# A change to a kernel

A Trainium2 kernel in raw Bass. Each change is traced through the code before it is run; then its result is given, and at the end why.

## The inputs

From the reference program:

~~~python
kernel_name = 'mk_lm_tower_d1_tok_ids256_r4_c5d1f5'
~~~

The reference program's inputs, by name, type and shape:

~~~text
x: int32 [2, 2048]
L0_tok_a_n: float32 [50257, 64]
L0_tok_b_n: float32 [50257, 64]
L0_tok_rule_transform: float32 [100, 64, 64]
L0_tok_token_rules: int32 [50257]
L0_tok_proj_w: float32 [64, 64]
L0_tok_proj_b: float32 [64]
L0_attn_key_matrices: float32 [8, 64, 64]
L0_attn_query_matrices: float32 [8, 64, 64]
L0_attn_value_in_matrices: float32 [8, 64, 64]
L0_attn_value_out_matrices: float32 [8, 64, 64]
L0_ffn_Wq_pk: float32 [64, 512]
L0_ffn_pk_keys: float32 [2, 64, 8, 32]
L0_ffn_Wq: float32 [64, 512]
L0_ffn_keys_table: float32 [32768, 64]
L0_ffn_values_table: float32 [32768, 64]
L0_ffn_Wo: float32 [512, 64]
~~~

## The kernel

This version passes the check below. Parts that the changes do not touch are left out, as marked.

~~~python
import math
from contextlib import ExitStack
import numpy as np
import concourse.bass as bass
from concourse import mybir
F32 = mybir.dt.float32
BF16 = mybir.dt.bfloat16
I32 = mybir.dt.int32
U32 = mybir.dt.uint32
ALU = mybir.AluOpType
ACT = mybir.ActivationFunctionType
AX = mybir.AxisListType.X
P = 128
BANK = 512
BLK = BANK // P
EPS = 1e-5
LOWEST = -3.0e38
TOPK = 16
# ... lines 19 to 25 left out
def staircase():
    runs, at = [], 0
# ... lines 28 to 35 left out
def lm_block(nc, x, a_n, b_n, rule_transform, token_rules, proj_w, proj_b, key_m, query_m, vin_m,
             vout_m, wq_pk, pk_keys, wq, keys_table, values_table, wo, out):
    NB, S = x.shape
    T = S // P
    VOCAB, D = a_n.shape
    H = key_m.shape[0]
    PAIRS = H // 2
    NRULES = rule_transform.shape[0]
    RC = NRULES // 2
    MG = 5
    RG = RC // MG
    NKEYS = pk_keys.shape[1]
    ROWS = keys_table.shape[0]
    HROWS = ROWS // H
    NP = 2 * H
    RUNS, NC = staircase()
    SLOTS = 4
    EQH = 2
    LEAD = 3
    RING = LEAD + 1
# ... lines 56 to 87 stand in the diff
    n_chunks = lambda t: (t + BLK) // BLK
    first_chunk, first_head, CHUNKS = {}, {}, 0
    for n, at in enumerate(order):
        first_chunk[at], first_head[at] = CHUNKS, n * H
        CHUNKS += H * n_chunks(at[1])
    with ExitStack() as ctx:
        def sb(name, shape, dt=F32):
            return ctx.enter_context(nc.sbuf_tensor(name, shape, dt))
# ... lines 96 to 98 left out
        v2 = sb("v2", [P, T, H, D + 1])
        x1T = sb("x1T", [P, S])
        x1 = sb("x1", [P, T, D + 1])
        e_a = sb("e_a", [P, 2, GT, D])
        e_b = sb("e_b", [P, 2, GT, D])
        quotient = sb("quotient", [P, T])
        rule_of = sb("rule_of", [P, T])
        ids = sb("ids", [P, T], I32)
        rule_i = sb("rule_i", [P, 2, GT], I32)
        rules = sb("rules", [P, RC, D])
        M1 = sb("M1", [P, H * D])
# ... lines 110 to 112 left out
        Wq = sb("Wq", [P, H * D])
        projT = sb("projT", [P, 2 * D])
        projb = sb("projb", [P, 1])
        ident = sb("ident", [P, P])
        ident_bf = sb("ident_bf", [P, P], BF16)
        mask = sb("mask", [P, P], BF16)
        half = sb("half", [P, 1])
        head_row = sb("head_row", [P, H, TOPK])
        place = sb("place", [P, NC])
        freq = sb("freq", [P, D])
        angular = sb("angular", [P, D])
        fT = sb("fT", [P, P])
        base2 = sb("base2", [P, P])
        rule_row = sb("rule_row", [P, P])
        masked = sb("masked", [P, 2, MG, P])
        h0 = sb("h0", [P, D])
        hT = sb("hT", [D, P])
        h1 = sb("h1", [P, RING, D])
        stats = sb("stats", [P, 6])
        meanvar = sb("meanvar", [P, 2])
        rs = sb("rs", [P, 4])
        xd = sb("xd", [P, 2, D])
        x2T = sb("x2T", [P, P])
        qT2 = sb("qT2", [P, RING, PAIRS, P])
        q1 = sb("q1", [P, H, P])
        q2 = sb("q2", [P, H, P])
        work = sb("work", [P, EQH * TOPK * NC])
        sv = sb("sv", [P, NP, TOPK])
        si = sb("si", [P, NP, TOPK], U32)
        jrow = sb("jrow", [P, H, TOPK])
        cand = sb("cand", [P, H, NC])
        cand_row = sb("cand_row", [P, H, NC])
        fv = sb("fv", [P, H, TOPK])
        fpos = sb("fpos", [P, H, TOPK], U32)
        fcode = sb("fcode", [P, H, TOPK])
        wsum = sb("wsum", [P, H])
        weight = sb("weight", [P, RING, H, TOPK])
        row_u = sb("row_u", [P, RING, H * TOPK], U32)
        G = sb("G", [P, SLOTS, TOPK, 2 * D])
# ... lines 152 to 154 left out
        probsT = sb("probsT", [P, 2, BANK])
        mx = sb("mx", [P, 2, 4])
        nmax = sb("nmax", [P, H])
        rec = sb("rec", [P, 2])
# ... lines 159 to 165 stand in the diff
        rawK, rawQ, rawVin, rawVout, rawWpk, rawPk, rawProj = (raw(n, 512) for n in range(7))
        KT, QT, VinT = (k2T[0:D, 2, n * 512:(n + 1) * 512] for n in range(3))
        WpkT = k2T[:, 2, 1536:1536 + 256].rearrange("p (c e) -> p c e", e=D)
        pkD = k2T[:, 3, 0:1024].rearrange("p (c k) -> p c k", c=4)
        s_wload = sem("weights_loaded"); s_table = sem("table_merged"); s_rules = sem("rules_loaded")
        s_const = sem("constants_made"); s_zero = sem("zeros_made"); s_cleared = sem("cleared"); s_pool = sem("pool_step")
        s_wT = sem("weights_transposed"); s_wTs = sem("weights_transposed_in_sbuf")
# ... lines 173 to 175 left out
        s_angle = sem("angles"); s_trig = sem("sin_cos"); s_four = sem("fourier_ready")
        s_fT = sem("fourier_transposed"); s_fTs = sem("fourier_transposed_in_sbuf")
        s_base = sem("base_and_rule"); s_bases = sem("base_and_rule_in_sbuf")
        s_mask = sem("masked_ready"); s_ruled = sem("masked_used");
        s_xd = sem("x1_ready"); s_xT = sem("x1_transposed"); s_xTs = sem("x1T_in_sbuf")
        s_q1 = sem("q1"); s_q1s = sem("q1_in_sbuf")
        s_qk = sem("scores_ready"); s_max = sem("max_ready"); s_exp = sem("probs_ready")
        s_tr = sem("probs_transposed"); s_pt = sem("probsT_in_sbuf"); s_pv = sem("pv_done")
        s_zTs = sem("zT_in_sbuf"); s_y = sem("head_projected"); s_acc = sem("head_added")
        s_hTs = sem("hT_in_sbuf"); s_h0 = sem("h0_ready")
        s_q2p = sem("q2_padded")
        s_h = sem("residual_added")
        s_x2 = sem("x2_ready"); s_x2T = sem("x2_transposed"); s_x2Ts = sem("x2T_in_sbuf")
        s_sim = sem("pk_scores"); s_sims = sem("pk_scores_in_sbuf")
        s_q2 = sem("q2"); s_q2s = sem("q2_in_sbuf")
        s_fd = sem("final_less_max"); s_fe = sem("final_exp")
        s_row = sem("rows_chosen")
# ... lines 193 to 197 left out
        with nc.Block() as setup:
            @setup.sync
            def _(sp):
                def load(dst, src):
                    sp.dma_start(dst, src).then_inc(s_wload, 16)
# ... lines 203 to 218 left out
            def _(pool):
                steps = [0]
                def step(ins):
# ... lines 222 to 231 left out
                step(nc.gpsimd.memset(half[0:D, :], 0.0))
                nc.gpsimd.iota(head_row[:], pattern=[[HROWS, H], [0, TOPK]], base=0, channel_multiplier=0,
                               allow_small_or_imprecise_dtypes=True)
                nc.gpsimd.iota(place[:], pattern=[[1, NC]], base=0, channel_multiplier=0,
                               allow_small_or_imprecise_dtypes=True)
                step(nc.gpsimd.iota(freq[:], pattern=[[1, D]], base=1, channel_multiplier=0,
                               allow_small_or_imprecise_dtypes=True))
                step(nc.gpsimd.tensor_scalar(place[:], place[:], float(CODE), None, ALU.mult))
                nc.gpsimd.memset(half[D:P, :], -1.0).then_inc(s_const, 1)
            @setup.scalar
            def _(act):
                act.dma_start(kv_table[:, 0:D], keys_table).then_inc(s_table, 16)
                act.dma_start(kv_table[:, D:2 * D], values_table).then_inc(s_table, 16)
                act.wait_ge(s_wT, 1)
                act.wait_ge(s_zero, 1)
                for dst, src in ((KT, SB[0]), (QT, SB[1]), (VinT, SB[2])):
                    nc.scalar.copy(dst, src[0:D, :])
                nc.scalar.copy(WpkT, SB[3][:, 0:256].rearrange("p (c e) -> p c e", e=D))
                for c in range(4):
                    for r in range(4):
# ... lines 252 to 258 stand in the diff
                nc.scalar.copy(WX1[0:D, :, 0:D], SB[1][0:D, :].rearrange("p (n e) -> p n e", e=D))
                for n in range(2):
                    last = nc.scalar.copy(A[0:D, n * 512:(n + 1) * 512], SB[2 + n][0:D, :])
                last.then_inc(s_wPs, 1)
            @setup.tensor
            def _(pe):
                pe.wait_ge(s_wload, 16 * 11)
                pe.wait_ge(s_const, 1)
                i64 = ident[0:D, 0:D]
                for n in range(H):
                    c = slice(n * D, (n + 1) * D)
                    nc.tensor.transpose(SB[0][0:D, c], rawK[:, c], i64)
                    nc.tensor.transpose(SB[1][0:D, c], rawQ[:, c], i64)
                    nc.tensor.transpose(SB[2][0:D, c], rawVin[:, c], i64)
# ... lines 273 to 279 stand in the diff
                    nc.tensor.matmul(SB[0][0:D, c], KT[:, c], QT[:, c], start=True, stop=True)
                    nc.tensor.matmul(SB[1][0:D, c], VinT[:, c], rawVout[:, c], start=True, stop=True)
                for c in range(4):
                    last = nc.tensor.matmul(SB[2 + c // 2][0:D, (c % 2) * 256:(c % 2 + 1) * 256], WpkT[:, c, :],
# ... lines 284 to 288 left out
            def _(dve):
                for zero in (M1[D:P, :], A[D:P, :], Wq[D:P, :], projT[D:P, :], fT[D:P, :], q1[:], q2[:], WX1[:], WX2[:]):
# ... lines 291 to 296 left out
                nc.vector.memset(x1[:, :, D:D + 1], 1.0)
                nc.vector.memset(v2[:, :, :, D:D + 1], 1.0)
        def batch(b):
            with nc.Block() as block:
                @block.sync
                def _(sp):
# ... lines 303 to 306 left out
                    for t in range(T):
                        sp.wait_ge(s_h, order.index((2, t)) + 1)
                        sp.dma_start(out_tiles[bass.ds(b, 1), t, :, :].rearrange("o p e -> p (o e)"),
                                     obuf[:, t % 2, :]).then_inc(s_out[t % 2], 16)
                    for n in range(2):
                        sp.wait_ge(s_out[n], 16 * T // 2)
                @block.gpsimd
                def _(pool):
                    def embedding(g):
                        if g >= 2:
                            pool.wait_ge(s_fT, GT * (g - 1))
                        for j in range(GT):
                            t = g * GT + j
                            at = bass.IndirectOffsetOnAxis(ap=ids[:, t:t + 1].bitcast(U32), axis=0)
                            e = g % 2
                            pool.indirect_dma_start(e_a[:, e, j, :], None, a_n, at).then_inc(s_emb[e], 16)
                            pool.indirect_dma_start(e_b[:, e, j, :], None, b_n, at).then_inc(s_emb[e], 16)
                            pool.indirect_dma_start(rule_i[:, e, j:j + 1], None, token_rules.unsqueeze(1), at).then_inc(s_emb[e], 16)
# ... lines 325 to 328 left out
                    for t in range(T):
# ... lines 330 to 332 left out
                        pool.wait_ge(s_row, t + 1)
                        for h in range(H):
# ... lines 335 to 337 left out
                            for r in range(TOPK):
                                c = h * TOPK + r
                                pool.indirect_dma_start(
                                    G[:, n % SLOTS, r, :], None, kv_table,
                                    bass.IndirectOffsetOnAxis(ap=row_u[:, t % RING, c:c + 1], axis=0),
                                ).then_inc(s_g[n % SLOTS], 16)
                    for e in range(2):
                        pool.wait_ge(s_emb[e], 16 * 3 * T // 2)
                    for slot in range(SLOTS):
                        pool.wait_ge(s_g[slot], 16 * TOPK * len(range(slot, T * H, SLOTS)))
                    nc.gpsimd.dma_reset(batch_sems)
                @block.scalar
                def _(act):
                    def attention(att, t):
                        g0, n0, n = first_chunk[att, t], first_head[att, t], n_chunks(t)
                        widths = [min(BLK, t + 1 - BLK * c) * P for c in range(n)]
                        total = H * n
                        def copy_probsT(k):
                            g, width = g0 + k, widths[k % n]
# ... lines 357 to 363 stand in the diff
                                act.wait_ge(s_y, n0 + h - 1)
                            nc.scalar.copy(zT[:, h % 2, :], VB[h % 2][0:D + 1, 0:P]).then_inc(s_zTs, 1)
                        def new_keys(k):
                            if att == 2 and k < total and k % (2 * n) == 0:
                                copy_pair(t, k // (2 * n), g0 + k)
                        for k in range(min(4, total)):
                            new_keys(k)
                        for k in range(total + 2):
# ... lines 372 to 377 stand in the diff
                                nc.scalar.activation(probs[:, g % 4, 0:widths[c]], SB[g % 4][:, 0:widths[c]], ACT.Exp,
                                                     bias=nmax[:, h:h + 1]).then_inc(s_exp, 1)
                            new_keys(k + 4)
                            if 1 <= k <= total:
                                copy_probsT(k - 1)
                            if k >= 2 and (k - 1) % n == 0:
                                copy_zT((k - 1) // n - 1)
                    def copy_pair(t, c, g):
                        act.wait_ge(s_comb, t * H + 2 * c + 2)
                        hs = slice(2 * c, 2 * c + 2)
                        nc.scalar.copy(k_rows[:, c * P:(c + 1) * P].rearrange("p (h f) -> p h f", f=D),
                                       kv[:, hs, 0:D]).then_inc(s_ks, 1)
                        nc.scalar.copy(v2[:, t, hs, 0:D], kv[:, hs, D:2 * D]).then_inc(s_vs, 1)
                        act.wait_ge(s_kT, t * PAIRS + c + 1)
                        nc.scalar.copy(k2T[:, c, t * P:(t + 1) * P], SB[g % 4][:, 0:P]).then_inc(s_kTs, 1)
# ... lines 393 to 419 stand in the diff
                        for n in range(2):
# ... lines 421 to 431 stand in the diff
                            rows = slice(r * D, (r + 1) * D)
                            last = nc.scalar.copy(q2[rows, r:H:2, :], qT2[rows, t % RING, :, :])
                        last.then_inc(s_q2p, 1)
                        attention(2, t)
# ... lines 436 to 441 stand in the diff
                            back(t)
                @block.tensor
                def _(pe):
                    def attention(att, t):
                        g0, n0, n = first_chunk[att, t], first_head[att, t], n_chunks(t)
                        blocks = [min(BLK, t + 1 - BLK * c) for c in range(n)]
                        total = H * n
                        def scores(k):
# ... lines 450 to 452 left out
                            if att == 2 and k % (2 * n) == 0:
                                pair = h // 2
                                pe.wait_ge(s_ks, t * PAIRS + pair + 1)
                                nc.tensor.transpose(SB[g % 4][:, 0:P], k_rows[:, pair * P:(pair + 1) * P],
                                                    ident[:]).then_inc(s_kT, 1)
                                pe.wait_ge(s_vs, t * PAIRS + pair + 1)
                                pe.wait_ge(s_kTs, t * PAIRS + pair + 1)
                            keys = slice(c * BANK, c * BANK + blocks[c] * P)
                            q = (q1 if att == 1 else q2)[:, h, :]
                            k_all = x1T[:, keys] if att == 1 else k2T[:, h // 2, keys]
                            diagonal = c == n - 1
                            last = nc.tensor.matmul(SB[g % 4][:, 0:blocks[c] * P], q, k_all, start=True, stop=not diagonal)
                            if diagonal:
                                last = nc.tensor.matmul(SB[g % 4][:, (blocks[c] - 1) * P:blocks[c] * P], ident_bf[:],
                                                        mask[:], start=False, stop=True)
                            last.then_inc(s_qk, 1)
# ... lines 469 to 478 stand in the diff
                            h, c, g = k // n, k % n, g0 + k
                            pe.wait_ge(s_pt, g + 1)
                            if c == 0 and n0 + h >= 2:
                                pe.wait_ge(s_acc, n0 + h - 1)
                            for j in range(blocks[c]):
                                at = c * BLK + j
                                v = x1[:, at, :] if att == 1 else v2[:, at, h, :]
                                last = nc.tensor.matmul(VB[h % 2][0:D + 1, 0:P], v, probsT[:, g % 2, j * P:(j + 1) * P],
                                                        start=at == 0, stop=at == t)
                            last.then_inc(s_pv, 1)
                        def project(h):
                            pe.wait_ge(s_zTs, n0 + h + 1)
                            nc.tensor.matmul(VB[h % 2][:, 0:D + 1], zT[:, h % 2, :], (WX1 if att == 1 else WX2)[:, h, :],
                                             start=True, stop=True).then_inc(s_y, 1)
                        for k in range(min(4, total)):
# ... lines 494 to 499 stand in the diff
                            if 1 <= k <= total:
                                weigh_values(k - 1)
# ... lines 502 to 542 stand in the diff
                        pe.wait_ge(s_q2s, done)
                    def back(t):
# ... lines 545 to 551 stand in the diff
                @block.vector
                def _(dve):
                    steps = [0]
                    def link(ins):
                        steps[0] += 1
                        ins.then_inc(s_dve, 1)
                        dve.wait_ge(s_dve, steps[0])
                    V = nc.vector
                    def divide_ids():
                        f, qa, qb, r = (work[:, n * T:(n + 1) * T] for n in range(4))
                        r0 = quotient[:]
                        inv = float(np.float32(1.0) / np.float32(VOCAB))
                        hi, lo = float(VOCAB // 256 * 256), float(VOCAB % 256)
                        dve.wait_ge(s_ids, 16)
                        link(V.tensor_copy(f, ids[:]))
                        link(V.tensor_scalar(r0, f, inv, None, ALU.mult))
                        link(V.tensor_scalar(qa.bitcast(I32), r0.bitcast(I32), -4096, None, ALU.bitwise_and))
                        link(V.tensor_tensor(qb, r0, qa, ALU.subtract))
                        link(V.scalar_tensor_tensor(r, qa, -hi, f, ALU.mult, ALU.add))
                        link(V.scalar_tensor_tensor(r, qa, -lo, r, ALU.mult, ALU.add))
# ... lines 572 to 575 left out
                    def embed(g):
                        shape = [P, GT, D]
# ... lines 578 to 586 left out
                        V.tensor_scalar(cs, cs, -1.0, math.pi / 2, ALU.mult, ALU.add).then_inc(s_angle, 1)
                        dve.wait_ge(s_trig, g + 1)
                        dve.wait_ge(s_emb[g % 2], 16 * 3 * GT * (g // 2 + 1))
# ... lines 590 to 593 left out
                        V.tensor_tensor(a, a, bb, ALU.add).then_inc(s_four, 1)
                    def layernorm_scale(src):
                        v, y, u = rs[:, 0:1], rs[:, 1:2], rs[:, 2:3]
                        link(V.bn_stats(stats[:], src))
                        link(V.bn_aggr(meanvar[:], stats[:]))
                        link(V.tensor_scalar(v, meanvar[:, 1:2], EPS, None, ALU.add))
                        link(V.tensor_scalar(u.bitcast(I32), v.bitcast(I32), 1, None, ALU.logical_shift_right))
                        link(V.tensor_scalar(y.bitcast(I32), u.bitcast(I32), -1.0, float(RSQRT_SEED), ALU.mult, ALU.add))
                        for _ in range(3):
                            link(V.tensor_scalar(u, y, y, v, ALU.mult, ALU.mult))
                            link(V.tensor_scalar(u, u, -0.5, 1.5, ALU.mult, ALU.add))
                            link(V.tensor_tensor(y, y, u, ALU.mult))
                    def combine_at(stage, tile, place):
                        for t, h in heads_at.get((stage, tile, place), ()):
                            n = t * H + h
                            slot = n % SLOTS
                            uses = len(range(slot, T * H, SLOTS))
                            if t:
                                dve.wait_ge(s_ks, (t - 1) * PAIRS + h // 2 + 1)
                                dve.wait_ge(s_vs, (t - 1) * PAIRS + h // 2 + 1)
                            dve.wait_ge(s_g[slot], 256 * (n // SLOTS + 1))
                            w = weight[:, t % RING, h, :]
                            acc = kv[:, h, :]
                            for r in range(TOPK):
                                if r == 0:
                                    last = V.tensor_scalar(acc, G[:, slot, 0, :], w[:, 0:1], None, ALU.mult)
                                else:
                                    link(last)
                                    last = V.scalar_tensor_tensor(acc, G[:, slot, r, :], w[:, r:r + 1], acc, ALU.mult, ALU.add)
                            last.then_inc(s_comb, 1)
                    def attention(att, t):
                        g0, n0, n = first_chunk[att, t], first_head[att, t], n_chunks(t)
                        widths = [min(BLK, t + 1 - BLK * c) * P for c in range(n)]
                        before, total = (h0[:], h1[:, t % RING, :]) if att == 1 else (h1[:, t % RING, :], obuf[:, t % 2, :])
                        def add(h):
                            dve.wait_ge(s_y, n0 + h + 1)
                            y = VB[h % 2]
                            link(V.reciprocal(rec[:, h % 2:h % 2 + 1], y[:, D:D + 1]))
                            last = V.scalar_tensor_tensor(total, y[:, 0:D], rec[:, h % 2:h % 2 + 1],
                                                          total if h else before, ALU.mult, ALU.add)
# ... lines 634 to 640 stand in the diff
                                    dve.wait_ge(s_qk, g + 1)
                                    dst = nmax[:, h:h + 1] if n == 1 else mx[:, h % 2, c:c + 1]
                                    last = V.tensor_reduce(dst, SB[g % 4][:, 0:widths[c]], AX, ALU.max, negate=n == 1)
                                if n > 1:
                                    link(last)
                                    last = V.tensor_reduce(nmax[:, h:h + 1], mx[:, h % 2, 0:n], AX, ALU.max, negate=True)
                                last.then_inc(s_max, 1)
# ... lines 648 to 724 stand in the diff
                        attention(2, t)
                    divide_ids()
# ... lines 727 to 732 stand in the diff
                            back(t)
        with nc.Fori(0, NB) as b:
            batch(b)
# ... lines 736 to 740 left out
def kernel(**inputs):
# ... lines 742 to 747 left out
    for name in _INS:
        a = _np.ascontiguousarray(inputs[name])
        arrays[f"in_{name}"] = a
        args.append(nc.dram_tensor(f"in_{name}", a.shape, _mybir.dt.from_np(a.dtype), kind="ExternalInput").ap())
# ... lines 752 to 756 left out
~~~

## The check

Each version is built for the chip and then run in the instruction-level simulator with its race detector on. The run must end, and the outputs must be finite and agree with the reference within bounds. A version can fail by a data race, a semaphore race, a deadlock, NaN or inf, wrong values, a read of memory that it has not written, or a refusal by the build. The simulator fills memory that was never written with NaN and refuses most reads of bytes that still belong to an earlier tile.

## Change 1, to the kernel above

~~~diff
--- before.py
+++ after.py
@@ -56,32 +56,35 @@
     GT = 4
     CODE = 2 * ROWS
     assert CODE * NC < 2**24
+    RS = RG // 5
+    assert H == 8 and RG == 5 * RS and H // EQH == 4
     assert D == 64 and NKEYS == D and NRULES % (2 * MG) == 0
     kv_table = nc.dram_tensor("kv_table", [ROWS, 2 * D], F32, kind="Internal").ap()
-    plan = []
+    plan = [("embed", 0), ("rows", 0)]
     def plan_front(t):
         if t < T:
-            if t % GT == 0:
-                plan.append(("embed", t // GT))
+            if (t + 1) % GT == 0 and t + 1 < T:
+                plan.append(("embed", (t + 1) // GT))
             plan.append(("front", t))
     for t in range(LEAD):
         plan_front(t)
+        plan.append(("choice", t))
     for t in range(T):
         if t:
             plan.append(("back", t - 1))
         plan_front(t + LEAD)
     plan.append(("back", T - 1))
+    chosen_in_back = lambda t: t + LEAD if t + LEAD < T else None
     heads_at = {}
     for t in range(T):
         if t == 0:
-            places = [("front", LEAD, p) for p in ("normed", 0, 2, 4, 6, "added", "parts", "rows")]
+            places = [("front", LEAD - 1, h) for h in (1, 3, 5, 7)] + [("front", LEAD, h) for h in (1, 3, 5, 7)]
         elif t + LEAD < T:
-            places = ([("back", t - 1, p) for p in (0, 2, 4, 6)] +
-                      [("front", t + LEAD, p) for p in ('normed', 2, 6, 'parts')])
+            places = [("back", t - 1, h) for h in (1, 3, 5, 7)] + [("front", t + LEAD, h) for h in (1, 3, 5, 7)]
         elif t < T - 1:
-            places = [("back", t - 1, p) for p in (0, 1, 2, 3, 4, 5, 6, 7)]
+            places = [("back", t - 1, h) for h in range(H)]
         else:
-            places = [("back", t - 1, p) for p in (0, 2, 4, 6)] + [("back", t, p) for p in (4, 4, 6, 6)]
+            places = [("back", t - 1, h) for h in (1, 3, 5, 7)] + [("back", t, h) for h in (4, 4, 6, 6)]
         for h in range(H):
             heads_at.setdefault(places[h], []).append((t, h))
     order = [(1 if what == "front" else 2, t) for what, t in plan if what in ("front", "back")]
@@ -159,7 +162,7 @@
         zT = sb("zT", [D + 1, 2, P])
         obuf = sb("obuf", [P, 2, D])
         bank = [ctx.enter_context(nc.psum_tensor(f"bank{i}", [P, BANK], F32)) for i in range(8)]
-        SB, TB, VB = bank[0:4], bank[4:6], bank[6:8]
+        SB, TB, VB, FB = bank[0:4], bank[4], bank[5:7], bank[7]
         trig = masked[:].rearrange("p a b c -> p (a b c)")[:, 0:4 * GT * D].rearrange("p (n t f) -> p n t f", n=4, f=D)
         scores_pk = work[:, 0:NP * NKEYS].rearrange("p (n k) -> p n k", k=NKEYS)
         raw = lambda n, width: k2T[0:D, n // 4, (n % 4) * 512:(n % 4) * 512 + width]
@@ -252,7 +255,7 @@
                         nc.scalar.copy(pkD[32 * r:32 * r + 32, c, D * r:D * r + D],
                                        SB[3][32 * r:32 * r + 32, 256 + D * c:256 + D * c + D])
                 for r in range(2):
-                    last = nc.scalar.copy(projT[0:D, r * D:(r + 1) * D], TB[0][0:D, 0:D])
+                    last = nc.scalar.copy(projT[0:D, r * D:(r + 1) * D], TB[0:D, 0:D])
                 last.then_inc(s_wTs, 1)
                 act.wait_ge(s_wP, 1)
                 nc.scalar.copy(M1[0:D, :], SB[0][0:D, :])
@@ -273,7 +276,7 @@
                 for c in range(4):
                     nc.tensor.transpose(SB[3][:, c * D:(c + 1) * D], rawWpk[:, c * P:(c + 1) * P], i64)
                     nc.tensor.transpose(SB[3][:, 256 + c * D:256 + (c + 1) * D], rawPk[:, c * P:(c + 1) * P], i64)
-                nc.tensor.transpose(TB[0][0:D, 0:D], rawProj[:, 0:D], i64).then_inc(s_wT, 1)
+                nc.tensor.transpose(TB[0:D, 0:D], rawProj[:, 0:D], i64).then_inc(s_wT, 1)
                 pe.wait_ge(s_wTs, 1)
                 for n in range(H):
                     c = slice(n * D, (n + 1) * D)
@@ -357,7 +360,7 @@
                             act.wait_ge(s_tr, g + 1)
                             if g >= 2:
                                 act.wait_ge(s_pv, g - 1)
-                            nc.scalar.copy(probsT[:, g % 2, 0:width], TB[g % 2][:, 0:width]).then_inc(s_pt, 1)
+                            nc.scalar.copy(probsT[:, g % 2, 0:width], TB[:, 0:width]).then_inc(s_pt, 1)
                         def copy_zT(h):
                             act.wait_ge(s_pv, g0 + (h + 1) * n)
                             if n0 + h >= 2:
@@ -372,6 +375,7 @@
                             if k < total:
                                 h, c, g = k // n, k % n, g0 + k
                                 if c == 0:
+                                    beside(att, t, h)
                                     act.wait_ge(s_max, n0 + h + 1)
                                 if g >= 4:
                                     act.wait_ge(s_tr, g - 3)
@@ -393,27 +397,46 @@
                     def embed(g):
                         act.wait_ge(s_angle, g + 1)
                         nc.scalar.activation(trig[:, 2:4, :, :], trig[:, 2:4, :, :], ACT.Sin).then_inc(s_trig, 1)
+                    def row_step(t, step):
+                        done = t + 1
+                        if step == 0:
+                            act.wait_ge(s_fT, done)
+                            nc.scalar.copy(fT[0:D, :], FB[0:D, 0:P]).then_inc(s_fTs, 1)
+                        elif step == 1:
+                            act.wait_ge(s_base, done)
+                            if t:
+                                act.wait_ge(s_mask, t * RG)
+                            nc.scalar.activation(base2[:], FB[:, P:2 * P], ACT.Identity, bias=projb[:, 0:1])
+                            nc.scalar.activation(rule_row[:], FB[:, 2 * P:3 * P], ACT.Identity,
+                                                 bias=half[:, 0:1]).then_inc(s_bases, 1)
+                        elif step == 7:
+                            act.wait_ge(s_ruled, done * RG)
+                            nc.scalar.copy(hT[:], FB[0:D, 0:P]).then_inc(s_hTs, 1)
+                    def rows_end(t):
+                        act.wait_ge(s_xT, t + 1)
+                        nc.scalar.copy(x1T[:, t * P:(t + 1) * P], FB[:, 2 * P:3 * P]).then_inc(s_xTs, 1)
+                    def choice_step(t, step):
+                        if step == 4:
+                            act.wait_ge(s_fd, t + 1)
+                            w = weight[:, t % RING, :, :]
+                            nc.scalar.activation(w, w, ACT.Exp).then_inc(s_fe, 1)
+                    def beside(att, t, h):
+                        if att == 1 and t + 1 < T:
+                            row_step(t + 1, h)
+                        if att == 2 and chosen_in_back(t) is not None:
+                            choice_step(chosen_in_back(t), h)
                     def front(t):
                         done = t + 1
-                        act.wait_ge(s_fT, done)
-                        nc.scalar.copy(fT[0:D, :], VB[0][0:D, 0:P]).then_inc(s_fTs, 1)
-                        act.wait_ge(s_base, done)
-                        if t:
-                            act.wait_ge(s_mask, t * RG)
-                        nc.scalar.activation(base2[:], VB[1][:, 0:P], ACT.Identity, bias=projb[:, 0:1])
-                        nc.scalar.activation(rule_row[:], VB[1][:, P:2 * P], ACT.Identity, bias=half[:, 0:1]).then_inc(s_bases, 1)
-                        act.wait_ge(s_ruled, done * RG)
-                        nc.scalar.copy(hT[:], VB[0][0:D, 0:P]).then_inc(s_hTs, 1)
-                        act.wait_ge(s_xT, done)
-                        nc.scalar.copy(x1T[:, t * P:(t + 1) * P], VB[0][:, 0:P]).then_inc(s_xTs, 1)
                         act.wait_ge(s_q1, done)
                         for r in range(2):
                             rows = slice(r * D, (r + 1) * D)
-                            last = nc.scalar.copy(q1[rows, r:H:2, :], VB[1][rows, :].rearrange("p (c q) -> p c q", q=P))
+                            last = nc.scalar.copy(q1[rows, r:H:2, :], FB[rows, :].rearrange("p (c q) -> p c q", q=P))
                         last.then_inc(s_q1s, 1)
                         attention(1, t)
+                        if t + 1 < T:
+                            rows_end(t + 1)
                         act.wait_ge(s_x2T, done)
-                        nc.scalar.copy(x2T[:], VB[0][:, 0:P]).then_inc(s_x2Ts, 1)
+                        nc.scalar.copy(x2T[:], FB[:, 0:P]).then_inc(s_x2Ts, 1)
                         act.wait_ge(s_sim, done)
                         if t:
                             act.wait_ge(s_row, t)
@@ -421,11 +444,8 @@
                             last = nc.scalar.copy(work[:, n * BANK:(n + 1) * BANK], SB[n][:, :])
                         last.then_inc(s_sims, 1)
                         act.wait_ge(s_q2, done)
-                        nc.scalar.mul(qT2[:, t % RING, :, :], VB[1][:, :].rearrange("p (c q) -> p c q", q=P),
+                        nc.scalar.mul(qT2[:, t % RING, :, :], FB[:, :].rearrange("p (c q) -> p c q", q=P),
                                       float(D) ** -0.5).then_inc(s_q2s, 1)
-                        act.wait_ge(s_fd, done)
-                        w = weight[:, t % RING, :, :]
-                        nc.scalar.activation(w, w, ACT.Exp).then_inc(s_fe, 1)
                     def back(t):
                         act.wait_ge(s_q2s, t + 1)
                         for r in range(2):
@@ -436,6 +456,13 @@
                     for what, t in plan:
                         if what == "embed":
                             embed(t)
+                        elif what == "rows":
+                            for step in range(H):
+                                row_step(t, step)
+                            rows_end(t)
+                        elif what == "choice":
+                            for step in range(H):
+                                choice_step(t, step)
                         elif what == "front":
                             front(t)
                         elif what == "back":
@@ -469,10 +496,10 @@
                         def transposes(k):
                             g = g0 + k
                             pe.wait_ge(s_exp, g + 1)
-                            if g >= 2:
-                                pe.wait_ge(s_pt, g - 1)
+                            if g >= 1:
+                                pe.wait_ge(s_pt, g)
                             for j in range(blocks[k % n]):
-                                last = nc.tensor.transpose(TB[g % 2][:, j * P:(j + 1) * P],
+                                last = nc.tensor.transpose(TB[:, j * P:(j + 1) * P],
                                                            probs[:, g % 4, j * P:(j + 1) * P], ident[:])
                             last.then_inc(s_tr, 1)
                         def weigh_values(k):
@@ -494,6 +521,8 @@
                             scores(k)
                         for k in range(total + 2):
                             if k < total:
+                                if k % n == 0 and att == 1 and t + 1 < T:
+                                    row_step(t + 1, k // n)
                                 transposes(k)
                             if k + 4 < total:
                                 scores(k + 4)
@@ -502,41 +531,50 @@
                             if k >= 2 and (k - 1) % n == 0:
                                 project((k - 1) // n - 1)
                         pe.wait_ge(s_h, order.index((att, t)) + 1)
+                    def row_step(t, step):
+                        done = t + 1
+                        if step == 0:
+                            if t % GT == 0:
+                                pe.wait_ge(s_four, t // GT + 1)
+                            nc.tensor.transpose(FB[0:D, 0:P], e_a[:, t // GT % 2, t % GT, :], ident[:]).then_inc(s_fT, 1)
+                        elif step == 1:
+                            pe.wait_ge(s_fTs, done)
+                            nc.tensor.matmul(FB[:, P:2 * P], projT[:], fT[:], start=True, stop=True)
+                            nc.tensor.matmul(FB[:, 2 * P:3 * P], rule_of[:, t:t + 1].to_broadcast([P, P]), ident[:],
+                                             start=True, stop=True).then_inc(s_base, 1)
+                        elif step < 7:
+                            for g in range((step - 2) * RS, (step - 1) * RS):
+                                pe.wait_ge(s_mask, t * RG + g + 1)
+                                for j in range(MG):
+                                    c = g * MG + j
+                                    last = nc.tensor.matmul(FB[0:D, 0:P], rules[:, c, :], masked[:, g % 2, j, :],
+                                                            start=c == 0, stop=c == RC - 1)
+                                last.then_inc(s_ruled, 1)
+                        elif step == 7:
+                            pe.wait_ge(s_hTs, done)
+                            nc.tensor.transpose(FB[:, P:P + D], hT[:], ident[0:D, 0:D]).then_inc(s_h0, 1)
+                    def rows_end(t):
+                        pe.wait_ge(s_xd, t + 1)
+                        nc.tensor.transpose(FB[:, 2 * P:3 * P], xd[:].rearrange("p r f -> p (r f)"), ident[:]).then_inc(s_xT, 1)
+                        pe.wait_ge(s_xTs, t + 1)
                     def front(t):
                         done = t + 1
-                        if t % GT == 0:
-                            pe.wait_ge(s_four, t // GT + 1)
-                        nc.tensor.transpose(VB[0][0:D, 0:P], e_a[:, t // GT % 2, t % GT, :], ident[:]).then_inc(s_fT, 1)
-                        pe.wait_ge(s_fTs, done)
-                        nc.tensor.matmul(VB[1][:, 0:P], projT[:], fT[:], start=True, stop=True)
-                        nc.tensor.matmul(VB[1][:, P:2 * P], rule_of[:, t:t + 1].to_broadcast([P, P]), ident[:],
-                                         start=True, stop=True).then_inc(s_base, 1)
-                        for g in range(RG):
-                            pe.wait_ge(s_mask, t * RG + g + 1)
-                            for j in range(MG):
-                                c = g * MG + j
-                                last = nc.tensor.matmul(VB[0][0:D, 0:P], rules[:, c, :], masked[:, g % 2, j, :],
-                                                        start=c == 0, stop=c == RC - 1)
-                            last.then_inc(s_ruled, 1)
-                        pe.wait_ge(s_hTs, done)
-                        nc.tensor.transpose(VB[1][:, 0:D], hT[:], ident[0:D, 0:D]).then_inc(s_h0, 1)
-                        pe.wait_ge(s_xd, done)
-                        nc.tensor.transpose(VB[0][:, 0:P], xd[:].rearrange("p r f -> p (r f)"), ident[:]).then_inc(s_xT, 1)
-                        pe.wait_ge(s_xTs, done)
                         for c in range(PAIRS):
-                            last = nc.tensor.matmul(VB[1][:, c * P:(c + 1) * P], M1[:, c * P:(c + 1) * P],
+                            last = nc.tensor.matmul(FB[:, c * P:(c + 1) * P], M1[:, c * P:(c + 1) * P],
                                                     x1T[:, t * P:(t + 1) * P], start=True, stop=True)
                         last.then_inc(s_q1, 1)
                         pe.wait_ge(s_q1s, done)
                         attention(1, t)
+                        if t + 1 < T:
+                            rows_end(t + 1)
                         pe.wait_ge(s_x2, done)
-                        nc.tensor.transpose(VB[0][:, 0:P], xd[:].rearrange("p r f -> p (r f)"), ident[:]).then_inc(s_x2T, 1)
+                        nc.tensor.transpose(FB[:, 0:P], xd[:].rearrange("p r f -> p (r f)"), ident[:]).then_inc(s_x2T, 1)
                         pe.wait_ge(s_x2Ts, done)
                         for n in range(2):
                             last = nc.tensor.matmul(SB[n][:, :], x2T[:], A[:, n * BANK:(n + 1) * BANK], start=True, stop=True)
                         last.then_inc(s_sim, 1)
                         for c in range(PAIRS):
-                            last = nc.tensor.matmul(VB[1][:, c * P:(c + 1) * P], Wq[:, c * P:(c + 1) * P], x2T[:],
+                            last = nc.tensor.matmul(FB[:, c * P:(c + 1) * P], Wq[:, c * P:(c + 1) * P], x2T[:],
                                                     start=True, stop=True)
                         last.then_inc(s_q2, 1)
                         pe.wait_ge(s_sims, done)
@@ -545,7 +583,11 @@
                         pe.wait_ge(s_q2p, t + 1)
                         attention(2, t)
                     for what, t in plan:
-                        if what == "front":
+                        if what == "rows":
+                            for step in range(H):
+                                row_step(t, step)
+                            rows_end(t)
+                        elif what == "front":
                             front(t)
                         elif what == "back":
                             back(t)
@@ -634,7 +676,11 @@
                             last.then_inc(s_acc, 1)
                             dve.wait_ge(s_acc, n0 + h + 1)
                         for h in range(H + 2):
+                            if att == 1 and t + 1 < T and h <= H:
+                                row_step(t + 1, h)
                             if h < H:
+                                if att == 2 and chosen_in_back(t) is not None:
+                                    choice_step(chosen_in_back(t), h)
                                 combine_at("front" if att == 1 else "back", t, h)
                                 for c in range(n):
                                     g = g0 + h * n + c
@@ -648,77 +694,87 @@
                             if h >= 2:
                                 add(h - 2)
                         nc.vector.sem_inc(s_h, 1)
-                    def top16(values, first, second, index, n):
-                        for rank, place_ in ((slice(0, 8), 0), (slice(8, 16), 1)):
+                    def top8(values, largest, index, rank, n):
+                        ranks = slice(rank, rank + 8)
+                        for j in range(n):
+                            last = V.max(largest[:, j, ranks], values[:, j, :])
+                        link(last)
+                        for j in range(n):
+                            last = V.max_index(index[:, j, ranks], largest[:, j, ranks], values[:, j, :])
+                        if rank + 8 < TOPK:
                             for j in range(n):
-                                last = V.max(first[:, j, rank], values[:, j, :])
-                            link(last)
-                            for j in range(n):
-                                last = V.max_index(index[:, j, rank], first[:, j, rank], values[:, j, :])
-                            if place_ == 0:
-                                for j in range(n):
-                                    last = V.match_replace(values[:, j, :], first[:, j, rank], values[:, j, :], LOWEST)
-                            link(last)
+                                last = V.match_replace(values[:, j, :], largest[:, j, ranks], values[:, j, :], LOWEST)
+                        link(last)
+                    def row_step(t, step):
+                        done = t + 1
+                        if 1 <= step < 6:
+                            dve.wait_ge(s_bases, done)
+                            for g in range((step - 1) * RS, step * RS):
+                                if t * RG + g >= 2:
+                                    dve.wait_ge(s_ruled, t * RG + g - 1)
+                                for j in range(MG):
+                                    last = V.scalar_tensor_tensor(masked[:, g % 2, j, :], rule_row[:],
+                                                                  2.0 * (g * MG + j), base2[:], ALU.is_equal, ALU.mult)
+                                last.then_inc(s_mask, 1)
+                        elif step == 8:
+                            dve.wait_ge(s_h0, done)
+                            link(V.tensor_copy(h0[:], FB[:, P:P + D]))
+                            layernorm_scale(h0[:])
+                            V.tensor_scalar(xd[:], h0[:].unsqueeze(1).to_broadcast([P, 2, D]), meanvar[:, 0:1],
+                                            rs[:, 1:2], ALU.subtract, ALU.mult)
+                            V.tensor_scalar(x1[:, t, 0:D], h0[:], meanvar[:, 0:1], rs[:, 1:2],
+                                            ALU.subtract, ALU.mult).then_inc(s_xd, 1)
                     def front(t):
-                        done = t + 1
-                        dve.wait_ge(s_bases, done)
-                        for g in range(RG):
-                            n = t * RG + g
-                            if t * RG + g >= 2:
-                                dve.wait_ge(s_ruled, n - 1)
-                            for j in range(MG):
-                                last = V.scalar_tensor_tensor(masked[:, g % 2, j, :], rule_row[:], 2.0 * (g * MG + j),
-                                                              base2[:], ALU.is_equal, ALU.mult)
-                            last.then_inc(s_mask, 1)
-                        dve.wait_ge(s_h0, done)
-                        link(V.tensor_copy(h0[:], VB[1][:, 0:D]))
-                        layernorm_scale(h0[:])
-                        V.tensor_scalar(xd[:], h0[:].unsqueeze(1).to_broadcast([P, 2, D]), meanvar[:, 0:1], rs[:, 1:2],
-                                        ALU.subtract, ALU.mult)
-                        V.tensor_scalar(x1[:, t, 0:D], h0[:], meanvar[:, 0:1], rs[:, 1:2],
-                                        ALU.subtract, ALU.mult).then_inc(s_xd, 1)
-                        combine_at("front", t, "normed")
                         attention(1, t)
                         h = h1[:, t % RING, :]
                         layernorm_scale(h)
+                        if t + 1 < T:
+                            dve.wait_ge(s_xT, t + 2)
                         V.tensor_scalar(xd[:], h.unsqueeze(1).to_broadcast([P, 2, D]), meanvar[:, 0:1], rs[:, 1:2],
                                         ALU.subtract, ALU.mult).then_inc(s_x2, 1)
-                        combine_at("front", t, "added")
-                        dve.wait_ge(s_sims, done)
-                        top16(scores_pk, sv, None, si, NP)
-                        combine_at("front", t, "parts")
-                        s0, s1, i0, i1 = sv[:, 0:H, :], sv[:, H:NP, :], si[:, 0:H, :], si[:, H:NP, :]
-                        link(V.scalar_tensor_tensor(jrow[:], i1, float(NKEYS), head_row[:], ALU.mult, ALU.add))
-                        for a, rows, n, at in RUNS:
-                            for dst, left, right in ((cand, s0, s1), (cand_row, i0, jrow)):
-                                if rows == 1:
-                                    o, l, r = (dst[:, :, at:at + n], left[:, :, a:a + 1].to_broadcast([P, H, n]),
-                                               right[:, :, 0:n])
-                                else:
-                                    shape = [P, H, rows, n]
-                                    o = dst[:, :, at:at + rows * n].rearrange("p h (a b) -> p h a b", b=n)
-                                    l = left[:, :, a:a + rows].unsqueeze(3).to_broadcast(shape)
-                                    r = right[:, :, 0:n].unsqueeze(2).to_broadcast(shape)
-                                last = V.tensor_tensor(o, l, r, ALU.add)
-                        link(last)
-                        link(V.tensor_tensor(cand_row[:], cand_row[:], place[:].unsqueeze(1).to_broadcast([P, H, NC]), ALU.add))
-                        top16(cand, fv, None, fpos, H)
+                    def choice_step(t, step):
+                        done = t + 1
                         w = weight[:, t % RING, :, :]
-                        V.tensor_tensor(w, fv[:], fv[:, :, 0:1].to_broadcast([P, H, TOPK]), ALU.subtract).then_inc(s_fd, 1)
-                        link(V.tensor_scalar(fcode[:], fpos[:], float(CODE), None, ALU.mult))
-                        for e in range(H // EQH):
-                            hs = slice(e * EQH, (e + 1) * EQH)
+                        if step == 0:
+                            dve.wait_ge(s_sims, done)
+                            top8(scores_pk, sv, si, 0, NP)
+                        elif step == 1:
+                            top8(scores_pk, sv, si, 8, NP)
+                            s0, s1, i0, i1 = sv[:, 0:H, :], sv[:, H:NP, :], si[:, 0:H, :], si[:, H:NP, :]
+                            link(V.scalar_tensor_tensor(jrow[:], i1, float(NKEYS), head_row[:], ALU.mult, ALU.add))
+                            for a, rows, n, at in RUNS:
+                                for dst, left, right in ((cand, s0, s1), (cand_row, i0, jrow)):
+                                    if rows == 1:
+                                        o, l, r = (dst[:, :, at:at + n], left[:, :, a:a + 1].to_broadcast([P, H, n]),
+                                                   right[:, :, 0:n])
+                                    else:
+                                        shape = [P, H, rows, n]
+                                        o = dst[:, :, at:at + rows * n].rearrange("p h (a b) -> p h a b", b=n)
+                                        l = left[:, :, a:a + rows].unsqueeze(3).to_broadcast(shape)
+                                        r = right[:, :, 0:n].unsqueeze(2).to_broadcast(shape)
+                                    last = V.tensor_tensor(o, l, r, ALU.add)
+                            link(last)
+                            link(V.tensor_tensor(cand_row[:], cand_row[:], place[:].unsqueeze(1).to_broadcast([P, H, NC]),
+                                                 ALU.add))
+                        elif step == 2:
+                            top8(cand, fv, fpos, 0, H)
+                        elif step == 3:
+                            top8(cand, fv, fpos, 8, H)
+                            V.tensor_tensor(w, fv[:], fv[:, :, 0:1].to_broadcast([P, H, TOPK]), ALU.subtract).then_inc(s_fd, 1)
+                            link(V.tensor_scalar(fcode[:], fpos[:], float(CODE), None, ALU.mult))
+                        else:
+                            hs = slice((step - 4) * EQH, (step - 3) * EQH)
                             far = work[:].rearrange("p (h r c) -> p h r c", h=EQH, c=NC)
                             shape = [P, EQH, TOPK, NC]
                             link(V.tensor_tensor(far, cand_row[:, hs, :].unsqueeze(2).to_broadcast(shape),
                                                  fcode[:, hs, :].unsqueeze(3).to_broadcast(shape), ALU.subtract))
                             link(V.tensor_reduce(fcode[:, hs, :], far, AX, ALU.min, apply_absolute_value=True))
-                        dve.wait_ge(s_fe, done)
-                        link(V.tensor_reduce(wsum[:], w, AX, ALU.add))
-                        link(V.reciprocal(wsum[:], wsum[:]))
-                        link(V.tensor_tensor(w, w, wsum[:].unsqueeze(2).to_broadcast([P, H, TOPK]), ALU.mult))
-                        V.tensor_copy(row_u[:, t % RING, :], fcode[:].rearrange("p h r -> p (h r)")).then_inc(s_row, 1)
-                        combine_at("front", t, "rows")
+                        if step == 7:
+                            dve.wait_ge(s_fe, done)
+                            link(V.tensor_reduce(wsum[:], w, AX, ALU.add))
+                            link(V.reciprocal(wsum[:], wsum[:]))
+                            link(V.tensor_tensor(w, w, wsum[:].unsqueeze(2).to_broadcast([P, H, TOPK]), ALU.mult))
+                            V.tensor_copy(row_u[:, t % RING, :], fcode[:].rearrange("p h r -> p (h r)")).then_inc(s_row, 1)
                     def back(t):
                         if t >= 2:
                             dve.wait_ge(s_out[t % 2], 16 * (t // 2))
@@ -727,6 +783,12 @@
                     for what, t in plan:
                         if what == "embed":
                             embed(t)
+                        elif what == "rows":
+                            for step in range(H + 1):
+                                row_step(t, step)
+                        elif what == "choice":
+                            for step in range(H):
+                                choice_step(t, step)
                         elif what == "front":
                             front(t)
                         elif what == "back":
~~~

### Trace

1. The diff in order.
 - Plan: adds `RS = RG // 5` and asserts. "embed" moves one tile earlier, "rows" 0 and "choice" 0..2 are added, and `heads_at` changes.
 - PSUM: `TB` becomes one bank (4), `VB` banks 5 and 6, `FB` bank 7. The setup transpose and `projT` copy follow.
 - ACT: `probsT` is copied from the single `TB`. `row_step`, `rows_end`, `choice_step` and `beside` are split out of `front`.
 - PE: `transposes` waits `s_pt >= g`. Row steps run inside attention 1, and `FB` replaces `VB` in front work.
 - DVE: `row_step(t+1, h)` for h = 0..8, `choice_step` inside back, `top8`, and a new wait on `s_xT`.

2. Sizes. The raw views index `k2T` up to column 2048, which suggests S = 2048 and T = 16. Large buffers per partition: G 32768, v2 33280, k2T 32768, x1T 8192, qT2 8192, probs near 8192, q1+q2 8192. With the rest the sum is roughly 196 KB before `rules`, which takes RC*256 bytes. Against about 208 KiB usable, RC = 75 (19200 B) would hardly fit and RC = 50 (12800 B) does. RG = RC/5 is thus most likely 10 or 5, and RS 2 or 1. The change adds no SBUF.

3. Does the masked ring deadlock when spread over heads? DVE step s writes groups (s-1)RS..sRS-1, and PE consumes them at step s+1.
 - RS = 2, tile base 0: DVE step 1 writes g0 and g1 without needing a ruled group of this tile. Step 2, before head 2's max, writes g2 after `s_ruled >= tRG+1` and g3 after +2.
 - PE gives those at k = 2n. It gets there after the exps of head 1, whose max DVE has already produced. The cycle is open.
 - Step 5 writes g8 and g9 after PE step 5 (g6, g7) at k = 5n, which needs head 4's max but not head 5's. This holds too.
 - RS = 3 would close a cycle (g2 in step 1 needs PE at head 2), but step 2 makes that size unlikely.

4. ACT and PE handshakes in `front(t)`.
 - PE step 0 at k=0 increments `s_fT`; ACT copies at k=0. PE step 1 at k=n waits `s_fTs`, already served.
 - ACT step 1 at k=n waits `s_base`. PE reaches k=n after transposes(n-1), which needs exp(n-1) and probsT copy n-2, both done by ACT iteration n-1. DVE step 1 then sees `s_bases`.
 - Step 7: ACT at 7n waits all `s_ruled`, which PE finished at 6n. PE at 7n waits `s_hTs`. DVE step 8 waits `s_h0` with adds 0..5 done, and the PE work before 7n needs at most acc of head 4. No wait points back.

5. Single `TB`: transposes(k) waits for copy k-1. ACT makes that copy in iteration k after exp(k), which needs only scores(k), issued four ahead. At g=0 no wait is needed. PE write after ACT read is ordered by `s_pt`, and the read after the write by `s_tr`.

6. Is bank `FB` ever touched by two engines at once?
 - The q1 matmuls are read by ACT and PE waits `s_q1s`. Step 0 writes 0:P, ACT reads it, and PE waits `s_fTs`. Step 1 writes P:3P, ACT reads it and increments `s_bases`.
 - PE's next write waits `s_mask`, which DVE increments only after `s_bases`, so the order is transitive.
 - Step 7 writes P:P+D after `s_hTs`, and DVE copies after `s_h0`. The `rows_end` transpose waits `s_xd`, which follows that copy. Then come `s_xTs`, `s_x2`, `s_x2Ts` and `s_q2s`.
 - Every hand-over closes by bank. The Trainium skill's PSUM page says a collision is by bank and quadrant whatever the columns, and that is satisfied.

7. Accumulation in `FB[0:D, 0:P]` spans steps 2..6 between attention matmuls. By the PSUM page, a start clears written-bits over the whole bank in its quadrants. The interleaved starts target SB, TB and VB; none lands in `FB` until step 7, after `stop` at c = RC-1. The group survives.

8. SBUF reuse by the early rows.
 - `h0` is overwritten at h=8, while attention t reads it only in add(0) at h=2.
 - `xd` is rewritten for x2 after `s_xT >= t+2`. The row write at h=8 follows an older x2 transpose, ordered by `s_h0` from in-order PE.
 - `x1[:, t+1]` and `x1T` column block t+1 are outside the blocks read by attention t.
 - `base2` and `rule_row` are rewritten after `s_mask >= t*RG`. `fT` and `hT` readers are covered by earlier `s_ruled` and `s_xT`.

9. Does `trig`, an alias of `masked`, clash? embed(1) precedes front(3); rows 3 finished in front(2) with DVE past `s_h0` of row 3, after all masked matmuls. Row 4 starts in front(3), and PE waits `s_four >= 2`. The same holds for g = 2 and 3.

10. Choice work. `work` for tile t is filled after `s_row >= t`. choice(3) runs in back(0), before front(4); choice(15) runs in back(12). In back(t) the ring slot (t+3)%4 equals that of tile t-1, already combined. `s_fd` comes at DVE head 3; ACT waits at head 4, giving `s_fe`, and DVE waits at head 7. Sound. `top8` runs rank 0 with replacement and then rank 8, equal to the old `top16`.

11. Combines. Tile 0: front(2) and front(3). Tile 1: back(0) and front(4). Tile 12: back(11) and front(15). Tiles 13 and 14: back(12) and back(13). Tile 15: back(14) and back(15). The order in n is monotone, so the `s_comb` counts match. Tile 13 head 2 in back(12) needs pair 1 copied; ACT does that at k=2n-4, inside head 1. Closed.

12. Pool. Lines 325 to 332, where embedding(g) is issued, are left out. At embed(2) before front(7), combines have reached tile 4 head 3, so Pool can be as far as tile 5. `s_fT >= 4` is met long before. Only an issue point as late as tile 6 would hang, and no printed line shows one.

13. Weighing. No fault follows from the printed lines. The remaining risks are the size of RG and Pool's hidden issue point. The riskiest new access is the `FB` group spread over heads beside ACT's reads of `FB`. It is closed by `pe.wait_ge(s_mask, t * RG + g + 1)` behind DVE's `dve.wait_ge(s_bases, done)`. The forecast is a pass.

Verdict before the run: it passes the check (chance of passing: 83 in 100).

### Result

The version deadlocked.

~~~text
DeadlockException: Deadlock detected!
simulate(): machine quiescent with 20 timeline(s) still parked — deadlock:
  core 0 I-1053: parked on SemWait { wait: SyncWait { sync_type: semaphore, id: 156, ant_name: Some("head_combined"), wait_mode: sem_ge_imm, wait_value: Some(10), wait_reg: None }, receive_overhead_ns: 8 }
  core 0 I-12641: parked on SemWait { wait: SyncWait { sync_type: semaphore, id: 133, ant_name: Some("probsT_in_sbuf"), wait_mode: sem_ge_imm, wait_value: Some(34), wait_reg: None }, receive_overhead_ns: 29 }
  core 0 I-23839: parked on SemWait { wait: SyncWait { sync_type: semaphore, id: 136, ant_name: Some("head_projected"), wait_mode: sem_ge_imm, wait_value: Some(33), wait_reg: None }, receive_overhead_ns: 7 }
[cut]
~~~

## Trying a fix

The message is cut, so ACT's place is recounted. In `back(0)`, n0 = g0 = 32 and n = 1. `s_pt` 34 is PE's `transposes(2)`, waiting for chunk 33; `s_y` 33 is DVE's `add(0)` behind PE; `s_comb` 10 is likely Pool awaiting a free slot. ACT in iteration 2 runs `new_keys(6)` before `copy_probsT(1)`. That `copy_pair` waits `s_kT` 4, which PE's `scores(6)` raises only after `transposes(2)`. The cycle closes. `pe.wait_ge(s_pt, g)` set it off; the old wait of g - 1 = 33 left slack. The single bank needs the new wait, so step 5 missed `new_keys` between exp and copy. Here ACT can copy first; moving that call covers every pair and chunk count, keeping `TB` single.

~~~diff
--- before.py
+++ after.py
@@ -382,7 +382,7 @@
                                 nc.scalar.activation(probs[:, g % 4, 0:widths[c]], SB[g % 4][:, 0:widths[c]], ACT.Exp,
                                                      bias=nmax[:, h:h + 1]).then_inc(s_exp, 1)
-                            new_keys(k + 4)
                             if 1 <= k <= total:
                                 copy_probsT(k - 1)
+                            new_keys(k + 4)
                             if k >= 2 and (k - 1) % n == 0:
                                 copy_zT((k - 1) // n - 1)
~~~

`copy_probsT(k - 1)` needs only `transposes(k - 1)` and the weighing of k - 3, both from earlier PE iterations. PE then passes `transposes(k)`, reaches `scores(k + 4)` and serves `s_kT`. No count, buffer or semaphore total changes. The run stopped in the first back tile, so later tiles with several chunks, and Pool's unprinted issue point for `embedding(2)`, may still hide a fault. The recount of the combines found none, and a pass is likely. Chance of passing: 82 in 100.

The patched version passed the check.

The pass confirms the recounted cycle and that no later tile hangs; Pool's owning the wait for 10 stays a guess at left-out lines, and the patched version was not run on a chip. The patch cures the fault and keeps the single `TB`. It puts the `k_rows` and `v2` copies of `copy_pair` behind the waits of `copy_probsT(k - 1)`; with PE's order as it stands, the `k2T` copy could not stand before that call with one `TB`. No other printed place needs mending.

## Why change 1 failed

The rule: on an engine that runs in program order, a release that stands behind a wait inherits that wait, and two such inheritances facing each other can never be met. Before the change the second `TB` bank let PE run one chunk ahead, past `transposes(k)` to `scores(k + 4)`. A chip would hang too (not run): the Trainium skill's hang page lists unsatisfiable semaphore waits as a cause.

The trace in hindsight. Step 5 went wrong: "ACT makes that copy in iteration k after exp(k), which needs only scores(k)". It skipped `new_keys(k + 4)`, assuming that nothing between the exp and the copy waits on PE. Reading `copy_pair` down to its `s_kT` wait, and walking back(0) through k=0, 1, 2, would have closed the cycle.

Step 11 placed `new_keys` correctly for tile 13 but never followed its `s_kT` wait, so its "Closed" was false: the same cycle stands at k=2n-4 in back(12). Steps 3 and 4 hand-ran the front attention, where `new_keys` does nothing because of `att == 2`; the back attention was never walked with the new `s_pt` count. Step 13 therefore named the wrong risks: the patched version passed with RG and Pool's issue point unchanged.

To carry over. When a buffer loses a slot and a wait for its release rises, here from `g - 1` to `g`, list every wait that the releasing engine meets before that release, in each mode of the loop, and check that none depends on work queued behind the new wait.
